# A change to a kernel

A Trainium2 kernel in Tile for eight cores. Each change is traced through the code before it is run; then its result is given, and at the end why.

## The reference

~~~python
import numpy as np
import jax
import jax.numpy as jnp
def _softmax(x, axis=-1):
    return jax.nn.softmax(x, axis=axis)
def _gelu(x):
    return jax.nn.gelu(x, approximate=True)
def _silu(x):
    return jax.nn.silu(x)
def _sigmoid(x):
    return jax.nn.sigmoid(x)
def _layernorm(x, axis=-1, eps=1e-05):
    m = jnp.mean(x, axis=axis, keepdims=True)
    v = jnp.var(x, axis=axis, keepdims=True)
    return (x - m) / jnp.sqrt(v + eps)
def _scatter_add(tgt, idx, src, axis=0):
    return tgt.at[idx].add(src)
def _segment_sum(src, seg, n):
    return jax.ops.segment_sum(src, seg, n)
kernel_name = 'mk_adj_preln_d1_adj_r2_91aaea'
def setup_float32(seed: int=0):
    np.random.seed(seed)
    _w = jnp.asarray
    def _rec_inputs():
        import jax
        import jax.numpy as jnp
        _gk = jax.random.key(0)
        x = 7.22e-05 + 1 * jax.random.normal(jax.random.fold_in(_gk, 1), (32, 256, 128), jnp.float32)
        _w = (1.0 + jnp.arange(256, dtype=jnp.float32)) ** (-0.5)
        _w = _w / _w.mean()
        _pij = jnp.clip(0.0078125 * _w[:, None] * _w[None, :], 0.0, 1.0)
        _a = jax.random.uniform(jax.random.fold_in(_gk, 2), (32, 256, 256)) < _pij
        _a = jnp.logical_or(_a, jnp.swapaxes(_a, -1, -2))
        _a = jnp.logical_or(_a, jnp.eye(256, dtype=bool))
        _af = _a.astype(jnp.float32)
        adj = _af
        return (x, adj)
    x, adj = _rec_inputs()
    def _L0_gnn_setup():
        import jax, jax.numpy as jnp
        import numpy as np
        from jax import lax
        DIM = 128
        EPS = 1e-05
        def _bn(h, g, b, m, v):
            scale = g / jnp.sqrt(v + EPS)
            return h * scale[None, :, None] + (b - m * scale)[None, :, None]
        def _conv1d(h, w, pad):
            return lax.conv_general_dilated(h, w, window_strides=(1,), padding=[(pad, pad)], dimension_numbers=('NCH', 'OIH', 'NCH'))
        key = jax.random.key(0)
        ks = jax.random.split(key, 16)
        bs, n, d = (16, 1024, DIM)
        s = 0.05
        return {'x': jax.random.normal(ks[0], (bs, n, d), jnp.float32), 'mask': jnp.ones((bs, n, n), jnp.float32), 'w_se': jax.random.normal(ks[1], (3, d), jnp.float32) * s, 'b_se': jnp.zeros((3,), jnp.float32), 'conv1_w': jax.random.normal(ks[2], (d, d, 1), jnp.float32) * s, 'bn1_g': jnp.ones((d,), jnp.float32), 'bn1_b': jnp.zeros((d,), jnp.float32), 'bn1_m': jnp.zeros((d,), jnp.float32), 'bn1_v': jnp.ones((d,), jnp.float32), 'conv2_w': jax.random.normal(ks[3], (d, d, 17), jnp.float32) * s, 'bn2_g': jnp.ones((d,), jnp.float32), 'bn2_b': jnp.zeros((d,), jnp.float32), 'bn2_m': jnp.zeros((d,), jnp.float32), 'bn2_v': jnp.ones((d,), jnp.float32), 'w_msg': jax.random.normal(ks[4], (d, d), jnp.float32) * s, 'b_msg': jnp.zeros((d,), jnp.float32), 'w_ih': jax.random.normal(ks[5], (3 * d, 2 * d), jnp.float32) * s, 'b_ih': jnp.zeros((3 * d,), jnp.float32), 'w_hh': jax.random.normal(ks[6], (3 * d, d), jnp.float32) * s, 'b_hh': jnp.zeros((3 * d,), jnp.float32)}
    _L0_gnn_all = _L0_gnn_setup()
    _L0_gnn_in = {k: v for k, v in _L0_gnn_all.items() if k in ('w_se', 'b_se', 'conv1_w', 'bn1_g', 'bn1_b', 'bn1_m', 'bn1_v', 'conv2_w', 'bn2_g', 'bn2_b', 'bn2_m', 'bn2_v', 'w_msg', 'b_msg', 'w_ih', 'b_ih', 'w_hh', 'b_hh')}
    del _L0_gnn_all
    return {'x': x, 'adj': adj, 'L0_gnn_w_se': _L0_gnn_in['w_se'], 'L0_gnn_b_se': _L0_gnn_in['b_se'], 'L0_gnn_conv1_w': _L0_gnn_in['conv1_w'], 'L0_gnn_bn1_g': _L0_gnn_in['bn1_g'], 'L0_gnn_bn1_b': _L0_gnn_in['bn1_b'], 'L0_gnn_bn1_m': _L0_gnn_in['bn1_m'], 'L0_gnn_bn1_v': _L0_gnn_in['bn1_v'], 'L0_gnn_conv2_w': _L0_gnn_in['conv2_w'], 'L0_gnn_bn2_g': _L0_gnn_in['bn2_g'], 'L0_gnn_bn2_b': _L0_gnn_in['bn2_b'], 'L0_gnn_bn2_m': _L0_gnn_in['bn2_m'], 'L0_gnn_bn2_v': _L0_gnn_in['bn2_v'], 'L0_gnn_w_msg': _L0_gnn_in['w_msg'], 'L0_gnn_b_msg': _L0_gnn_in['b_msg'], 'L0_gnn_w_ih': _L0_gnn_in['w_ih'], 'L0_gnn_b_ih': _L0_gnn_in['b_ih'], 'L0_gnn_w_hh': _L0_gnn_in['w_hh'], 'L0_gnn_b_hh': _L0_gnn_in['b_hh']}
def reference_float32(x, adj, L0_gnn_w_se, L0_gnn_b_se, L0_gnn_conv1_w, L0_gnn_bn1_g, L0_gnn_bn1_b, L0_gnn_bn1_m, L0_gnn_bn1_v, L0_gnn_conv2_w, L0_gnn_bn2_g, L0_gnn_bn2_b, L0_gnn_bn2_m, L0_gnn_bn2_v, L0_gnn_w_msg, L0_gnn_b_msg, L0_gnn_w_ih, L0_gnn_b_ih, L0_gnn_w_hh, L0_gnn_b_hh):
    import jax
    import jax.numpy as jnp
    def _L0_gnn_ref(x, mask, w_se, b_se, conv1_w, bn1_g, bn1_b, bn1_m, bn1_v, conv2_w, bn2_g, bn2_b, bn2_m, bn2_v, w_msg, b_msg, w_ih, b_ih, w_hh, b_hh):
        import jax, jax.numpy as jnp
        import numpy as np
        from jax import lax
        DIM = 128
        EPS = 1e-05
        def _bn(h, g, b, m, v):
            scale = g / jnp.sqrt(v + EPS)
            return h * scale[None, :, None] + (b - m * scale)[None, :, None]
        def _conv1d(h, w, pad):
            return lax.conv_general_dilated(h, w, window_strides=(1,), padding=[(pad, pad)], dimension_numbers=('NCH', 'OIH', 'NCH'))
        d = x.shape[-1]
        xc = jnp.transpose(x, (0, 2, 1))
        h = _bn(_conv1d(xc, conv1_w, 0), bn1_g, bn1_b, bn1_m, bn1_v)
        h = jax.nn.relu(h)
        h = _bn(_conv1d(h, conv2_w, 8), bn2_g, bn2_b, bn2_m, bn2_v)
        x_conv = jnp.transpose(jax.nn.relu(h + xc), (0, 2, 1))
        s = x @ w_se.T + b_se
        sq = jnp.sum(s * s, axis=-1)
        dist = sq[:, :, None] + sq[:, None, :] - 2.0 * jnp.einsum('bnd,bmd->bnm', s, s)
        A = jnp.exp(-dist) * mask
        msg = jax.nn.relu(x @ w_msg.T + b_msg)
        x_nmp = jnp.einsum('bnm,bmd->bnd', A, msg)
        x_in = jnp.concatenate([x_conv, x_nmp], axis=-1)
        gi = x_in @ w_ih.T + b_ih
        gh = x @ w_hh.T + b_hh
        gi_r, gi_z, gi_n = (gi[..., :d], gi[..., d:2 * d], gi[..., 2 * d:])
        gh_r, gh_z, gh_n = (gh[..., :d], gh[..., d:2 * d], gh[..., 2 * d:])
        r = jax.nn.sigmoid(gi_r + gh_r)
        z = jax.nn.sigmoid(gi_z + gh_z)
        nn_ = jnp.tanh(gi_n + r * gh_n)
        return (1.0 - z) * nn_ + z * x
    h = jnp.maximum(_layernorm(x, axis=-1), 0.0)
    x = x + _L0_gnn_ref(h, adj, L0_gnn_w_se, L0_gnn_b_se, L0_gnn_conv1_w, L0_gnn_bn1_g, L0_gnn_bn1_b, L0_gnn_bn1_m, L0_gnn_bn1_v, L0_gnn_conv2_w, L0_gnn_bn2_g, L0_gnn_bn2_b, L0_gnn_bn2_m, L0_gnn_bn2_v, L0_gnn_w_msg, L0_gnn_b_msg, L0_gnn_w_ih, L0_gnn_b_ih, L0_gnn_w_hh, L0_gnn_b_hh)
    return x
_drawn_inputs = setup_float32
def setup_float32(seed=0):
    import zlib
    import numpy as np
    out = dict(_drawn_inputs(seed))
    spreads = {'L0_gnn_b_se': (0.0, 0.8),
     'L0_gnn_bn1_g': (1.0, 0.6),
     'L0_gnn_bn1_b': (0.0, 0.344),
     'L0_gnn_bn1_m': (0.0, 0.338),
     'L0_gnn_bn1_v': (1.0, 0.6),
     'L0_gnn_bn2_g': (1.0, 0.6),
     'L0_gnn_bn2_b': (0.0, 0.531),
     'L0_gnn_bn2_m': (0.0, 0.512),
     'L0_gnn_bn2_v': (1.0, 0.6),
     'L0_gnn_b_msg': (0.0, 0.1),
     'L0_gnn_b_ih': (0.0, 0.1),
     'L0_gnn_b_hh': (0.0, 0.341)}
    factors = {}
    for name, (base, spread) in spreads.items():
        noise = np.random.default_rng([zlib.crc32(name.encode()), seed]).standard_normal(out[name].shape)
        drawn = base * np.exp(spread * noise) if base else spread * noise
        out[name] = jnp.asarray(drawn.astype(out[name].dtype))
    for name, factor in factors.items():
        out[name] = (out[name] * factor).astype(out[name].dtype)
    return out
def setup_inputs():
    return {k: jnp.asarray(v).astype(jnp.bfloat16) for k, v in setup_float32(0).items()}
def reference(**inputs):
    out = reference_float32(**{k: v.astype(jnp.float32) for k, v in inputs.items()})
    return jax.tree.map(lambda v: v.astype(jnp.bfloat16), out)
~~~

## The kernel

This version passes the check below. Lines that stand in the diff are not repeated here, as marked.

~~~python
# ... lines 1 to 5 stand in the diff
N_CORES = 8
BF = mybir.dt.bfloat16
F32 = mybir.dt.float32
ACT = mybir.ActivationFunctionType
ALU = mybir.AluOpType
EPS = 1e-5
# ... lines 12 to 17 stand in the diff
def kernel(tc, ins, outs):
# ... lines 19 to 24 stand in the diff
        if t is None:
            return ap[:].rearrange("(p o) -> p o", o=1)
# ... lines 27 to 301 stand in the diff
                    def phys(r):
# ... lines 303 to 330 stand in the diff
~~~

## The check

Each version is built for the chip and then run in the instruction-level simulator with its race detector on. The run must end, and the outputs must be finite and agree with the reference within bounds. A version can fail by a data race, a semaphore race, a deadlock, NaN or inf, wrong values, a read of memory that it has not written, or a refusal by the build. The simulator fills memory that was never written with NaN and refuses most reads of bytes that still belong to an earlier tile. Tile gives a tile its slot at its first write; tiles of one tag take their slots in the order in which the code first writes them, while other ready work may be reordered; a deadlock over slots is found when the kernel is built.

## Change 1, to the kernel above

~~~diff
--- before.py
+++ after.py
@@ -1,5 +1,3 @@
-import concourse.bass as bass
-import concourse.tile as tile
 from concourse import mybir
 from concourse.libnrt import logical_to_physical_core_id, PhysicalAddress
 from concourse.replica_groups import get_dma_mask_from_physical
@@ -12,6 +10,7 @@
 NG = 4
 PADW = 272
 TAPS = 17
+ZW = 32
 W8 = ("core_a", "core_b", "hbm")
 def input_shard_spec():
     return {"x": (W8, None, None), "adj": (W8, None, None)}
@@ -19,6 +18,7 @@
     nc = tc.nc
     out = outs[0]
     x, adj = ins["x"], ins["adj"]
+    PE, A, V, G, S = nc.tensor, nc.scalar, nc.vector, nc.gpsimd, nc.sync
     def inp(name):
         return ins["L0_gnn_" + name]
     def col(ap, t=None):
@@ -27,275 +27,337 @@
         return ap[:].rearrange("(t p) -> p t", p=128)
     with (
         tc.sbuf_pool(name="const", bufs=1) as const,
-        tc.sbuf_pool(name="work", bufs=2) as work,
-        tc.psum_pool(name="trp", bufs=3) as trp,
-        tc.psum_pool(name="mmp", bufs=5) as mmp,
+        tc.psum_pool(name="psum", bufs=8) as psum,
+        tc.manual_schedule(),
     ):
-        ident = const.tile([128, 128], BF, name="ident")
-        hident = const.tile([128, 128], BF, name="hident")
-        ones = const.tile([1, 128], BF, name="ones")
-        x_nat = const.tile([128, NG, 2, 128], BF, name="x_nat")
-        adj_nat = const.tile([128, NG, 2, 256], BF, name="adj_nat")
-        w2n = const.tile([128, 128, TAPS], BF, name="w2n")
-        w2s = const.tile([128, 128, TAPS], BF, name="w2s")
-        w2t = const.tile([128, TAPS, 128], BF, name="w2t")
-        wsm = const.tile([128, 2, 128], BF, name="wsm")
-        wse = const.tile([3, 128], BF, name="wse")
-        wsmt = const.tile([128, 3, 128], BF, name="wsmt")
-        wih = const.tile([128, 3, 256], BF, name="wih")
-        whh = const.tile([128, 3, 128], BF, name="whh")
-        wiht = const.tile([128, 6, 128], BF, name="wiht")
-        whht = const.tile([128, 3, 128], BF, name="whht")
-        bn = const.tile([128, 4, 2], BF, name="bn")
-        bsd = const.tile([128, 2], F32, name="bsd")
-        bsc = const.tile([128, 2], F32, name="bsc")
-        bsh = const.tile([128, 2], F32, name="bsh")
-        bih = const.tile([128, 3], BF, name="bih")
-        bhh = const.tile([128, 3], BF, name="bhh")
-        brz = const.tile([128, 2], F32, name="brz")
-        bhn = const.tile([128, 1], F32, name="bhn")
-        bnn = const.tile([128, 1], F32, name="bnn")
-        bms = const.tile([1, 131], BF, name="bms")
-        h0 = const.tile([128, NG, PADW], BF, name="h0")
-        h1 = const.tile([128, NG, PADW], BF, name="h1")
-        recv = const.tile([128, N_CORES, NG, 256], BF, name="recv")
+        def sb(shape, name, dt=BF):
+            return const.tile(shape, dt, name=name)
+        def bank(shape, dt=F32):
+            return psum.tile(shape, dt, name="bank", tag="bank")
+        ident = sb([128, 128], "ident")
+        e0 = sb([128, 128], "e0")
+        warm = sb([128, 512], "warm")
+        x_nat = sb([128, NG, 2, 128], "x_nat")
+        adj_nat = sb([128, NG, 2, 256], "adj_nat")
+        w2n = sb([128, 128, TAPS], "w2n")
+        w2s = sb([128, 128, TAPS], "w2s")
+        w2t = sb([128, TAPS, 128], "w2t")
+        wc1 = sb([128, 128], "wc1")
+        wmg = sb([128, 128], "wmg")
+        wse = sb([3, 128], "wse")
+        wc1t = sb([128, 128], "wc1t")
+        wmgt = sb([128, 128], "wmgt")
+        wset = sb([128, 2, 3], "wset")
+        wih = sb([128, 3, 256], "wih")
+        whh = sb([128, 3, 128], "whh")
+        wiht = sb([128, 6, 128], "wiht")
+        whht = sb([128, 3, 128], "whht")
+        bn = [sb([128, 4], "bnp%d" % i) for i in range(2)]
+        rsd = [sb([128, 1], "rsd%d" % i, F32) for i in range(2)]
+        bsc = [sb([128, 1], "bsc%d" % i, F32) for i in range(2)]
+        bsh = [sb([128, 1], "bsh%d" % i, F32) for i in range(2)]
+        bih = sb([128, 3], "bih")
+        bhh = sb([128, 3], "bhh")
+        brz = sb([128, 2], "brz", F32)
+        bhn = sb([128, 1], "bhn", F32)
+        bnn = sb([128, 1], "bnn", F32)
+        bms = sb([128, 131], "bms")
+        junk = sb([1, 8], "junk", F32)
+        eps = sb([128, 1], "eps", F32)
+        h0 = sb([128, NG, PADW], "h0")
+        h1 = sb([128, NG, PADW], "h1")
+        hn = sb([128, NG, 2, 128], "hn")
+        Z = sb([128, 2, (NG + 1) * ZW], "Z")
+        sp = sb([128, 2, NG, 3], "sp", F32)
+        sq = sb([128, 2, NG], "sq", F32)
+        ab = sb([128, 2, 256], "ab")
+        recv = sb([128, N_CORES, NG, 256], "recv")
+        ob = sb([128, NG, 2, 128], "ob")
         def xh(g0):
             return x[g0:g0 + 2].rearrange("g (p c) d -> p g c d", c=2)
         def ah(g0):
             return adj[g0:g0 + 2].rearrange("g (p c) m -> p g c m", c=2)
-        nc.sync.dma_start(x_nat[:, 0:2], xh(0))
-        nc.scalar.dma_start(w2n[:], inp("conv2_w")[:])
-        nc.sync.dma_start(x_nat[:, 2:4], xh(2))
-        nc.sync.dma_start(wsm[:, 0], inp("conv1_w")[:].rearrange("o i k -> o (i k)"))
-        nc.sync.dma_start(wsm[:, 1], inp("w_msg")[:])
-        nc.sync.dma_start(wse[:], inp("w_se")[:])
-        nc.scalar.dma_start(adj_nat[:, 0:2], ah(0))
-        nc.scalar.dma_start(adj_nat[:, 2:4], ah(2))
-        nc.sync.dma_start(wih[:], inp("w_ih")[:].rearrange("(t p) i -> p t i", p=128))
-        nc.sync.dma_start(whh[:], inp("w_hh")[:].rearrange("(t p) i -> p t i", p=128))
-        nc.gpsimd.memset(ident[:], 1.0)
-        nc.gpsimd.affine_select(
+        w2d = inp("conv2_w")
+        S.dma_start(x_nat[:, 0:2], xh(0))
+        A.dma_start(wc1[:], inp("conv1_w")[:].rearrange("o i k -> o (i k)"))
+        S.dma_start(w2n[:, 0:64], w2d[:, 0:64])
+        A.dma_start(bn[1][:, 0:1], col(inp("bn2_v")))
+        S.dma_start(bn[1][:, 1:2], col(inp("bn2_g")))
+        A.dma_start(w2n[:, 64:128], w2d[:, 64:128])
+        S.dma_start(x_nat[:, 2:4], xh(2))
+        S.dma_start(wmg[:], inp("w_msg")[:])
+        S.dma_start(wse[:], inp("w_se")[:])
+        S.dma_start(adj_nat[:, 0:2], ah(0))
+        S.dma_start(adj_nat[:, 2:4], ah(2))
+        S.dma_start(wih[:], inp("w_ih")[:].rearrange("(t p) i -> p t i", p=128))
+        S.dma_start(whh[:], inp("w_hh")[:].rearrange("(t p) i -> p t i", p=128))
+        V.memset(warm[:], 0.0)
+        V.memset(junk[:], 0.0)
+        V.memset(eps[:], EPS)
+        V.memset(ident[:], 1.0)
+        V.memset(e0[:], 0.0)
+        V.memset(e0[0:1, :], 1.0)
+        V.memset(bms[:], 0.0)
+        for t in (h0, h1):
+            V.memset(t[:, :, 0:8], 0.0)
+            V.memset(t[:, :, 264:272], 0.0)
+        V.memset(Z[:], 0.0)
+        zv = Z[:].rearrange("p c (g k) -> p c g k", k=ZW)[:, :, 0:NG]
+        V.memset(zv[:, :, :, 18:20], -1.0)
+        A.activation(junk[:], junk[:], ACT.Sqrt)
+        for k, nm in enumerate("vgmb"):
+            G.dma_start(bn[0][:, k:k + 1], col(inp("bn1_" + nm)))
+        G.affine_select(
             out=ident[:], in_=ident[:], pattern=[[-1, 128]], compare_op=ALU.is_equal,
             fill=0.0, base=0, channel_multiplier=1,
         )
-        for k, nm in enumerate(("v", "g", "m", "b")):
-            for j in (1, 0):
-                nc.gpsimd.dma_start(bn[:, k, j:j + 1], col(inp("bn%d_%s" % (j + 1, nm))))
-        nc.gpsimd.dma_start(bms[:, 0:128], inp("b_msg")[:].rearrange("(o d) -> o d", o=1))
-        nc.gpsimd.dma_start(bms[:, 128:131], inp("b_se")[:].rearrange("(o d) -> o d", o=1))
-        nc.gpsimd.dma_start(bih[:], col(inp("b_ih"), 3))
-        nc.gpsimd.dma_start(bhh[:], col(inp("b_hh"), 3))
-        nc.vector.memset(ones[:], 1.0)
-        for t in (h0, h1):
-            nc.vector.memset(t[:, :, 0:8], 0.0)
-            nc.vector.memset(t[:, :, 264:272], 0.0)
-        nc.scalar.mul(hident[:], ident[:], 0.5)
-        def layer_norm(g0):
-            st = work.tile([128, 4, 6], F32, name="st")
-            mv = work.tile([128, 4, 2], F32, name="mv")
-            sd = work.tile([128, 4], F32, name="sd")
-            rs = work.tile([128, 4], F32, name="rs")
-            hn = work.tile([128, 4, 128], BF, name="hn")
-            xs = x_nat[:, g0:g0 + 2].rearrange("p g c d -> p (g c) d")
+        wps = bank([128, 512])
+        for _ in range(15):
+            PE.matmul(wps[:], warm[:, 0:128], warm[:], start=True, stop=True)
+        def ln_stats(hf):
+            st = sb([128, 4, 6], "st%d" % hf, F32)
+            mv = sb([128, 4, 2], "mv%d" % hf, F32)
+            xs = x_nat[:, 2 * hf:2 * hf + 2].rearrange("p g c d -> p (g c) d")
             for k in range(4):
-                nc.vector.bn_stats(st[:, k], xs[:, k])
+                V.bn_stats(st[:, k], xs[:, k])
             for k in range(4):
-                nc.vector.bn_aggr(mv[:, k], st[:, k])
-            nc.vector.tensor_scalar(sd[:], mv[:, :, 1], EPS, None, ALU.add)
-            nc.scalar.activation(sd[:], sd[:], ACT.Sqrt)
-            nc.vector.reciprocal(rs[:], sd[:])
-            for k in range(4):
-                nc.vector.tensor_scalar(
-                    hn[:, k], xs[:, k], mv[:, k, 0:1], rs[:, k:k + 1], ALU.subtract, ALU.mult
-                )
-            ps = trp.tile([128, 8, 128], BF, name="tr")
-            for k in range(4):
-                nc.tensor.transpose(ps[:, k], hn[:, k], ident[:])
-            nc.scalar.activation(
-                h0[:, g0:g0 + 2, 8:264].rearrange("d g (p c) -> d g c p", c=2),
-                ps[:, 0:4].rearrange("d (g c) p -> d g c p", c=2), ACT.Relu,
-            )
-        layer_norm(0)
-        nc.vector.tensor_scalar(bsd[:], bn[:, 0], EPS, None, ALU.add)
-        nc.scalar.activation(bsd[:], bsd[:], ACT.Sqrt)
-        nc.vector.reciprocal(bsc[:], bsd[:])
-        nc.vector.tensor_tensor(bsc[:], bsc[:], bn[:, 1], ALU.mult)
-        nc.vector.tensor_tensor(bsh[:], bsc[:], bn[:, 2], ALU.mult)
-        nc.vector.tensor_tensor(bsh[:], bn[:, 3], bsh[:], ALU.subtract)
-        nc.vector.tensor_scalar(w2s[:], w2n[:], bsc[:, 1:2], None, ALU.mult)
-        ps = trp.tile([128, 8, 128], BF, name="tr")
-        nc.tensor.transpose(ps[:, 0], wsm[:, 0], ident[:])
-        nc.tensor.transpose(ps[:, 1], wsm[:, 1], ident[:])
-        nc.tensor.transpose(ps[:, 2, 0:4][:, 0:3], wse[:], ident[0:3, 0:3])
-        nc.scalar.copy(wsmt[:, 0:2], ps[:, 0:2])
-        nc.scalar.copy(wsmt[:, 2, 0:3], ps[:, 2, 0:3])
-        layer_norm(2)
-        for k0, k1 in ((0, 6), (6, 12), (12, 17)):
-            ps = trp.tile([128, 8, 128], BF, name="tr")
+                V.bn_aggr(mv[:, k], st[:, k])
+            return mv
+        def ln_rstd(hf, mv):
+            rs = sb([128, 4], "rs%d" % hf, F32)
+            sd = sb([128, 4], "sd%d" % hf, F32)
+            A.activation(sd[:], mv[:, :, 1], ACT.Sqrt, bias=eps[:])
+            V.reciprocal(rs[:], sd[:])
+            return rs
+        def ln_norm(hf, mv, rs, k):
+            V.tensor_scalar(hn[:, 2 * hf + k // 2, k % 2], x_nat[:, 2 * hf + k // 2, k % 2],
+                            mv[:, k, 0:1], rs[:, k:k + 1], ALU.subtract, ALU.mult)
+        def bn_rstd(i):
+            sd = sb([128, 1], "bsd%d" % i, F32)
+            A.activation(sd[:], bn[i][:, 0:1], ACT.Sqrt, bias=eps[:])
+            V.reciprocal(rsd[i][:], sd[:])
+        def bn_scale(i):
+            V.tensor_tensor(bsc[i][:], rsd[i][:], bn[i][:, 1:2], ALU.mult)
+        def bn_shift(i):
+            tmp = sb([128, 1], "bnt%d" % i, F32)
+            V.tensor_tensor(tmp[:], bsc[i][:], bn[i][:, 2:3], ALU.mult)
+            V.tensor_tensor(bsh[i][:], bn[i][:, 3:4], tmp[:], ALU.subtract)
+        def h_tr(ps, g):
+            for c in range(2):
+                PE.transpose(ps[:, g % 2, c], hn[:, g, c], ident[:])
+        def h_relu(ps, g):
+            A.activation(h0[:, g, 8:264].rearrange("d (p c) -> d c p", c=2), ps[:, g % 2], ACT.Relu)
+        mv0 = ln_stats(0)
+        bn_rstd(1)
+        rs0 = ln_rstd(0, mv0)
+        G.dma_start(bms[0:1, 128:131], inp("b_se")[:].rearrange("(o d) -> o d", o=1))
+        G.dma_start(bms[0:1, 0:128], inp("b_msg")[:].rearrange("(o d) -> o d", o=1))
+        bn_scale(1)
+        for k in range(4):
+            ln_norm(0, mv0, rs0, k)
+        V.tensor_scalar(w2s[:, 0:64], w2n[:, 0:64], bsc[1][:], None, ALU.mult)
+        V.tensor_scalar(w2s[:, 64:128], w2n[:, 64:128], bsc[1][:], None, ALU.mult)
+        wt = bank([128, 4, 128], BF)
+        PE.transpose(wt[:, 0], wc1[:], ident[:])
+        V.tensor_copy(wc1t[:], wt[:, 0])
+        hps = bank([128, 2, 2, 128], BF)
+        h_tr(hps, 0)
+        h_relu(hps, 0)
+        h_tr(hps, 1)
+        h_relu(hps, 1)
+        bn_rstd(0)
+        for k, nm in ((2, "m"), (3, "b")):
+            G.dma_start(bn[1][:, k:k + 1], col(inp("bn2_" + nm)))
+        bn_scale(0)
+        bn_shift(0)
+        def conv1(hf):
+            ps = bank([128, 2, 256])
+            PE.matmul(ps[:], wc1t[:], h0[:, 2 * hf:2 * hf + 2, 8:264], start=True, stop=True)
+            A.activation(h1[:, 2 * hf:2 * hf + 2, 8:264], ps[:], ACT.Relu, bias=bsh[0][:], scale=bsc[0][:])
+        def w2_tr(k0, k1):
+            ps = bank([128, 8, 128], BF)
             for k in range(k0, k1):
-                nc.tensor.transpose(ps[:, k - k0], w2s[:, :, k], ident[:])
-            nc.any.tensor_copy(w2t[:, k0:k1], ps[:, 0:k1 - k0])
-        def conv1(g0):
-            ps = mmp.tile([128, 2, 256], F32, name="mm")
-            nc.tensor.matmul(ps[:], wsmt[:, 0], h0[:, g0:g0 + 2, 8:264], start=True, stop=True)
-            nc.scalar.activation(
-                h1[:, g0:g0 + 2, 8:264], ps[:], ACT.Relu, bias=bsh[:, 0:1], scale=bsc[:, 0:1]
-            )
+                PE.transpose(ps[:, k - k0], w2s[:, :, k], ident[:])
+            return ps[:, 0:k1 - k0]
+        pa = w2_tr(0, 6)
+        V.tensor_copy(w2t[:, 0:6], pa)
+        conv1(0)
+        pb = w2_tr(6, 12)
+        V.tensor_copy(w2t[:, 6:12], pb)
+        pc = w2_tr(12, 17)
+        A.copy(w2t[:, 12:17], pc)
+        mv1 = ln_stats(1)
+        rs1 = ln_rstd(1, mv1)
+        A.activation(junk[:], junk[:], ACT.Tanh)
+        G.dma_start(bih[:], col(inp("b_ih"), 3))
+        G.dma_start(bhh[:], col(inp("b_hh"), 3))
+        for k in range(4):
+            ln_norm(1, mv1, rs1, k)
+        PE.transpose(wt[:, 1], wmg[:], ident[:])
+        PE.transpose(wt[:, 2, 0:4][:, 0:3], wse[:], ident[0:3, 0:3])
+        A.copy(wmgt[:], wt[:, 1])
+        for j in range(2):
+            A.copy(wset[:, j], wt[:, 2, 0:3])
+        def mask_tr(hf):
+            mk = bank([128, 2, 2, 2, 128], BF)
+            for g in range(2):
+                a = adj_nat[:, 2 * hf + g].rearrange("p c (q k) -> p c k q", k=2)
+                for mc in range(2):
+                    for c in range(2):
+                        PE.transpose(mk[:, g, mc, c], a[:, c, mc], ident[:])
+            return mk
         def chunk(t, g, c, pad=8):
             return t[:, g, pad:pad + 256].rearrange("d (p c) -> d c p", c=2)[:, c]
-        sAB = [None, None]
-        msg = [None, None]
-        xn = [None, None]
-        xc = [None, None]
-        def structure(hf):
-            g0 = 2 * hf
-            ps = mmp.tile([128, 512], F32, name="mm")
-            sps = ps[:, 0:12].rearrange("p (c g r) -> p c g r", c=2, g=2)
-            for c in range(2):
-                for g in range(2):
-                    nc.tensor.matmul(sps[:, c, g], chunk(h0, g0 + g, c), wsmt[:, 2, 0:3],
-                                     start=True, stop=False)
-                    nc.tensor.matmul(sps[:, c, g], ones[:], bms[:, 128:131],
-                                     start=False, stop=True)
-            s = work.tile([128, 2, 2, 3], F32, name="s")
-            nc.scalar.copy(s[:], sps)
-            A = work.tile([128, 2, 2, 32], BF, name="A")
-            B = work.tile([128, 2, 2, 32], BF, name="B")
-            p = work.tile([128, 2, 2, 3], F32, name="p")
-            q = work.tile([128, 2, 2], F32, name="q")
-            e = nc.gpsimd
-            e.memset(A[:], 0.0)
-            e.memset(B[:], 0.0)
-            e.memset(A[:, :, :, 12:14], -1.0)
-            e.memset(B[:, :, :, 14:16], 1.0)
-            e.tensor_copy(B[:, :, :, 0:3], s[:])
-            e.tensor_copy(B[:, :, :, 6:9], s[:])
-            e.tensor_tensor(B[:, :, :, 3:6], s[:], B[:, :, :, 0:3], ALU.subtract)
-            e.tensor_copy(B[:, :, :, 9:12], B[:, :, :, 3:6])
-            e.tensor_scalar(A[:, :, :, 0:3], B[:, :, :, 0:3], 2.0, None, ALU.mult)
-            e.tensor_scalar(A[:, :, :, 3:6], B[:, :, :, 0:3], 2.0, None, ALU.mult)
-            e.tensor_scalar(A[:, :, :, 6:9], B[:, :, :, 3:6], 2.0, None, ALU.mult)
-            e.tensor_scalar(A[:, :, :, 9:12], B[:, :, :, 3:6], 2.0, None, ALU.mult)
-            e.tensor_tensor(p[:], s[:], s[:], ALU.mult)
-            e.tensor_tensor(q[:], p[:, :, :, 0], p[:, :, :, 1], ALU.add)
-            e.tensor_tensor(q[:], q[:], p[:, :, :, 2], ALU.add)
-            e.tensor_copy(B[:, :, :, 12], q[:])
-            e.tensor_tensor(B[:, :, :, 13], q[:], B[:, :, :, 12], ALU.subtract)
-            e.tensor_scalar(A[:, :, :, 14:16], B[:, :, :, 12:14], -1.0, None, ALU.mult)
-            pt = trp.tile([128, 8, 128], BF, name="tr")
-            for c in range(2):
-                nc.tensor.transpose(pt[0:64, c], A[:, c].rearrange("p g r -> p (g r)"), ident[:])
-                nc.tensor.transpose(pt[0:64, 2 + c], B[:, c].rearrange("p g r -> p (g r)"), ident[:])
-            ab = work.tile([64, 2, 256], BF, name="ab")
-            nc.scalar.copy(ab[:].rearrange("k t n -> k (t n)"),
-                           pt[0:64, 0:4].rearrange("k t n -> k (t n)"))
-            sAB[hf] = ab
-        def messages(hf):
-            g0 = 2 * hf
-            ps = mmp.tile([128, 2, 2, 128], F32, name="mm")
-            m = work.tile([128, 2, 2, 128], BF, name="msg")
+        def conv2_mm(ps, gs, taps):
+            for k in taps:
+                if k < 0:
+                    PE.matmul(ps, ident[:], h0[:, gs, 8:264], start=True, stop=False)
+                else:
+                    PE.matmul(ps, w2t[:, k], h1[:, gs, k:k + 256], start=False, stop=k == TAPS - 1)
+        mk = [None, None]
+        msg = [sb([128, 2, 2, 128], "msg%d" % i) for i in range(2)]
+        def msg_mm(hf):
+            ps = bank([128, 2, 2, 128])
             for g in range(2):
                 for c in range(2):
-                    nc.tensor.matmul(ps[:, g, c], chunk(h0, g0 + g, c), wsmt[:, 1],
-                                     start=True, stop=False)
-                    nc.tensor.matmul(ps[:, g, c], ones[:], bms[:, 0:128], start=False, stop=True)
-            nc.scalar.activation(m[:], ps[:], ACT.Relu)
-            msg[hf] = m
-        def attend(hf):
-            g0 = 2 * hf
-            mk = trp.tile([128, 2, 2, 2, 128], BF, name="tr")
-            for g in range(2):
-                a = adj_nat[:, g0 + g].rearrange("p c (q k) -> p c k q", k=2)
-                for mc in range(2):
-                    for c in range(2):
-                        nc.tensor.transpose(mk[:, g, mc, c], a[:, c, mc], ident[:])
-            ab = sAB[hf]
-            am = work.tile([128, 2, 2, 256], BF, name="am")
-            nps = mmp.tile([128, 2, 256], F32, name="mm")
-            dps = [mmp.tile([128, 2, 256], F32, name="mm") for _ in range(2)]
+                    PE.matmul(ps[:, g, c], chunk(h0, 2 * hf + g, c), wmgt[:], start=g + c == 0, stop=False)
+            PE.matmul(ps[:].rearrange("p g c d -> p (g c) d"), e0[:],
+                      bms[:, 0:128].unsqueeze(1).to_broadcast([128, 4, 128]), start=False, stop=True)
+            A.activation(msg[hf][:], ps[:], ACT.Relu)
+        c2a = bank([128, 2, 256])
+        conv2_mm(c2a[:], slice(0, 2), range(-1, 7))
+        mk[0] = mask_tr(0)
+        hps = bank([128, 2, 2, 128], BF)
+        h_tr(hps, 2)
+        h_relu(hps, 2)
+        h_tr(hps, 3)
+        h_relu(hps, 3)
+        conv2_mm(c2a[:], slice(0, 2), range(7, 14))
+        conv1(1)
+        sps = bank([128, 2, NG, 2, 3])
+        for c in range(2):
+            for g in range(NG):
+                PE.matmul(sps[:, c, g], chunk(h0, g, c), wset[:], start=g + c == 0, stop=False)
+        PE.matmul(sps[:].rearrange("p c g s r -> p (c g s) r"), e0[:],
+                  bms[:, 128:131].unsqueeze(1).to_broadcast([128, 16, 3]), start=False, stop=True)
+        conv2_mm(c2a[:], slice(0, 2), range(14, 17))
+        s6 = sps[:].rearrange("p c g s r -> p c g (s r)")
+        V.tensor_copy(zv[:, :, :, 3:9], s6)
+        A.activation(sp[:], s6[:, :, :, 0:3], ACT.Square, scale=0.5 ** 0.5)
+        V.tensor_tensor(zv[:, :, :, 0:3], s6[:, :, :, 0:3], zv[:, :, :, 3:6], ALU.subtract)
+        V.tensor_reduce(sq[:], sp[:], mybir.AxisListType.X, ALU.add)
+        V.tensor_tensor(zv[:, :, :, 9:12], s6[:, :, :, 0:3], zv[:, :, :, 3:6], ALU.subtract)
+        V.tensor_copy(zv[:, :, :, 15], sq[:])
+        V.tensor_copy(zv[:, :, :, 21], sq[:])
+        V.tensor_tensor(zv[:, :, :, 16], sq[:], zv[:, :, :, 15], ALU.subtract)
+        V.tensor_tensor(zv[:, :, :, 22], sq[:], zv[:, :, :, 15], ALU.subtract)
+        bn_shift(1)
+        xc = sb([128, NG, 256], "xc")
+        A.activation(xc[:, 0:2], c2a[:], ACT.Relu, bias=bsh[1][:])
+        msg_mm(0)
+        mk[1] = mask_tr(1)
+        zp = bank([128, 2, 2, 128], BF)
+        for w in range(2):
+            for c in range(2):
+                PE.transpose(zp[:, w, c], Z[:, c, 3 * w:3 * w + 128], ident[:])
+        V.tensor_copy(ab[:], zp[:].rearrange("k w c p -> k w (c p)"))
+        msg_mm(1)
+        G.tensor_scalar(whh[:, 2], whh[:, 2], 0.5, None, ALU.mult)
+        G.tensor_tensor(brz[:], bih[:, 0:2], bhh[:, 0:2], ALU.add)
+        G.tensor_scalar(brz[:], brz[:], 0.5, None, ALU.mult)
+        G.tensor_scalar(bhn[:], bhh[:, 2:3], 0.5, None, ALU.mult)
+        G.tensor_tensor(bnn[:], bih[:, 2:3], bhn[:], ALU.add)
+        ps = bank([128, 8, 128], BF)
+        for t in range(3):
+            for b in range(2):
+                PE.transpose(ps[:, 2 * t + b], wih[:, t, b * 128:b * 128 + 128], ident[:])
+        V.tensor_copy(wiht[:], ps[:, 0:6])
+        ps = bank([128, 8, 128], BF)
+        for t in range(3):
+            PE.transpose(ps[:, t], whh[:, t], ident[:])
+        V.tensor_copy(whht[:], ps[:, 0:3])
+        ex = sb([128, NG, 2, 256], "ex")
+        am = sb([128, NG, 2, 256], "am")
+        xn = sb([128, NG, 256], "xn")
+        def dist(g):
+            ps = bank([128, 2, 256])
+            r = slice(32 * g, 32 * g + 32)
             for mc in range(2):
-                for g in range(2):
-                    r = slice(32 * g, 32 * g + 32)
-                    nc.tensor.matmul(dps[g][:, mc], ab[r, 0, mc * 128:mc * 128 + 128], ab[r, 1],
-                                     start=True, stop=True)
-            for g in range(2):
-                ex = work.tile([128, 2, 256], BF, name="ex")
-                nc.scalar.activation(ex[:], dps[g][:], ACT.Exp)
-                nc.vector.tensor_tensor(
-                    am[:, g], ex[:], mk[:, g].rearrange("m a c p -> m a (c p)"), ALU.mult)
+                PE.matmul(ps[:, mc], ab[r, 0, mc * 128:mc * 128 + 128], ab[r, 1],
+                          start=True, stop=True)
+            A.activation(ex[:, g], ps[:], ACT.Exp, scale=2.0)
+            V.tensor_tensor(am[:, g], ex[:, g], mk[g // 2][:, g % 2].rearrange("m a c p -> m a (c p)"), ALU.mult)
+        def nmp(hf):
+            ps = bank([128, 2, 256])
             for g in range(2):
                 for mc in range(2):
-                    nc.tensor.matmul(nps[:, g], msg[hf][:, g, mc], am[:, g, mc],
-                                     start=mc == 0, stop=mc == 1)
-            xn[hf] = work.tile([128, 2, 256], BF, name="xn")
-            nc.vector.tensor_copy(xn[hf][:].rearrange("d g (p c) -> d g c p", c=2),
-                                  nps[:].rearrange("d g (c p) -> d g c p", c=2))
-        def conv2(hf):
-            g0 = 2 * hf
-            ps = mmp.tile([128, 2, 256], F32, name="mm")
-            nc.tensor.matmul(ps[:], ident[:], h0[:, g0:g0 + 2, 8:264], start=True, stop=False)
-            for k in range(TAPS):
-                nc.tensor.matmul(ps[:], w2t[:, k], h1[:, g0:g0 + 2, k:k + 256],
-                                 start=False, stop=k == TAPS - 1)
-            xc[hf] = work.tile([128, 2, 256], BF, name="xc")
-            nc.scalar.activation(xc[hf][:], ps[:], ACT.Relu, bias=bsh[:, 1:2])
-        ob = [const.tile([128, 2, 256], BF, name="ob%d" % i) for i in range(2)]
-        def gru(hf):
-            g0 = 2 * hf
-            hh = h0[:, g0:g0 + 2, 8:264]
-            def gate(t):
-                ps = mmp.tile([128, 2, 256], F32, name="mm")
-                nc.tensor.matmul(ps[:], whht[:, t], hh, start=True, stop=False)
-                nc.tensor.matmul(ps[:], wiht[:, 2 * t + 1], xn[hf][:], start=False, stop=False)
-                nc.tensor.matmul(ps[:], wiht[:, 2 * t], xc[hf][:], start=False, stop=t < 2)
-                return ps
-            p2 = mmp.tile([128, 2, 256], F32, name="mm")
-            nc.tensor.matmul(p2[:], whht[:, 2], hh, start=True, stop=True)
-            rp = gate(0)
-            tr = work.tile([128, 2, 256], BF, name="tr_")
-            nc.scalar.activation(tr[:], rp[:], ACT.Tanh, bias=brz[:, 0:1], scale=0.5)
-            zp = gate(1)
-            np_ = gate(2)
-            q = work.tile([128, 2, 256], BF, name="q_")
-            nc.vector.scalar_tensor_tensor(q[:], p2[:], bhn[:], tr[:], ALU.add, ALU.mult)
-            nc.tensor.matmul(np_[:], ident[:], q[:], start=False, stop=True)
-            tz = work.tile([128, 2, 256], BF, name="tz")
-            nc.scalar.activation(tz[:], zp[:], ACT.Tanh, bias=brz[:, 1:2], scale=0.5)
-            nn = work.tile([128, 2, 256], BF, name="nn")
-            nc.scalar.activation(nn[:], np_[:], ACT.Tanh, bias=bnn[:])
-            d = work.tile([128, 2, 256], BF, name="d_")
-            nc.vector.tensor_tensor(d[:], hh, nn[:], ALU.subtract)
-            e = work.tile([128, 2, 256], BF, name="e_")
-            nc.vector.scalar_tensor_tensor(e[:], tz[:], 1.0, d[:], ALU.add, ALU.mult)
-            po = mmp.tile([128, 2, 2, 128], F32, name="mm")
-            for g in range(2):
+                    PE.matmul(ps[:, g], msg[hf][:, g, mc], am[:, 2 * hf + g, mc],
+                              start=mc == 0, stop=mc == 1)
+            V.tensor_copy(xn[:, 2 * hf:2 * hf + 2].rearrange("d g (p c) -> d g c p", c=2),
+                          ps[:].rearrange("d g (c p) -> d g c p", c=2))
+        def gru_pre(gs):
+            n = gs.stop - gs.start
+            hh = h0[:, gs, 8:264]
+            p = [bank([128, n, 256]) for _ in range(4)]
+            PE.matmul(p[3][:], whht[:, 2], hh, start=True, stop=True)
+            for t in range(2):
+                PE.matmul(p[t][:], whht[:, t], hh, start=True, stop=False)
+                PE.matmul(p[t][:], wiht[:, 2 * t + 1], xn[:, gs], start=False, stop=False)
+            PE.matmul(p[2][:], whht[:, 2], hh, start=True, stop=False)
+            PE.matmul(p[2][:], wiht[:, 5], xn[:, gs], start=False, stop=False)
+            return p
+        def gru_main(gs, p, nm):
+            n = gs.stop - gs.start
+            hh = h0[:, gs, 8:264]
+            rp, zp, np_, p2 = p
+            def t_(name):
+                return sb([128, n, 256], name + nm)
+            PE.matmul(rp[:], wiht[:, 0], xc[:, gs], start=False, stop=True)
+            tr = t_("tr")
+            A.activation(tr[:], rp[:], ACT.Tanh, bias=brz[:, 0:1], scale=0.5)
+            PE.matmul(np_[:], wiht[:, 4], xc[:, gs], start=False, stop=False)
+            PE.matmul(zp[:], wiht[:, 2], xc[:, gs], start=False, stop=True)
+            q = t_("q")
+            V.scalar_tensor_tensor(q[:], p2[:], bhn[:], tr[:], ALU.add, ALU.mult)
+            tz = t_("tz")
+            A.activation(tz[:], zp[:], ACT.Tanh, bias=brz[:, 1:2], scale=0.5)
+            return rp, tz, np_, q
+        def gru_mid(gs, np_, q, nm):
+            n = gs.stop - gs.start
+            PE.matmul(np_[:], ident[:], q[:], start=False, stop=True)
+            nn = sb([128, n, 256], "nn" + nm)
+            A.activation(nn[:], np_[:], ACT.Tanh, bias=bnn[:])
+            return nn
+        def gru_post(gs, tz, nn, nm):
+            n = gs.stop - gs.start
+            hh = h0[:, gs, 8:264]
+            zc = sb([128, n, 256], "zc" + nm)
+            V.tensor_scalar(zc[:], tz[:], 0.5, 0.5, ALU.mult, ALU.add)
+            d = sb([128, n, 256], "d" + nm)
+            V.tensor_tensor(d[:], hh, nn[:], ALU.subtract)
+            e = sb([128, n, 256], "e" + nm)
+            V.tensor_tensor(e[:], zc[:], d[:], ALU.mult)
+            f = sb([128, n, 256], "f" + nm)
+            V.tensor_tensor(f[:], nn[:], e[:], ALU.add)
+            return f
+        def gru_out(gs, f):
+            n = gs.stop - gs.start
+            po = bank([128, n, 2, 128], BF)
+            for g in range(n):
                 for c in range(2):
-                    nc.tensor.matmul(po[:, g, c], chunk(nn, g, c, 0), ident[:], start=True, stop=False)
-                    nc.tensor.matmul(po[:, g, c], chunk(e, g, c, 0), hident[:], start=False, stop=True)
-            nc.vector.tensor_tensor(ob[hf][:].rearrange("p g (c d) -> p g c d", c=2), po[:],
-                                    x_nat[:, g0:g0 + 2], ALU.add)
-        conv1(0)
-        structure(0)
-        conv1(2)
-        structure(1)
-        messages(0)
-        messages(1)
-        nc.gpsimd.tensor_scalar(whh[:, 2], whh[:, 2], 0.5, None, ALU.mult)
-        ps = trp.tile([128, 8, 128], BF, name="tr")
-        for t in range(3):
-            for b in range(2):
-                nc.tensor.transpose(ps[:, 2 * t + b], wih[:, t, b * 128:b * 128 + 128], ident[:])
-        nc.any.tensor_copy(wiht[:], ps[:, 0:6])
-        ps = trp.tile([128, 8, 128], BF, name="tr")
-        for t in range(3):
-            nc.tensor.transpose(ps[:, t], whh[:, t], ident[:])
-        nc.any.tensor_copy(whht[:], ps[:, 0:3])
-        nc.gpsimd.tensor_tensor(brz[:], bih[:, 0:2], bhh[:, 0:2], ALU.add)
-        nc.gpsimd.tensor_scalar(brz[:], brz[:], 0.5, None, ALU.mult)
-        nc.gpsimd.tensor_scalar(bhn[:], bhh[:, 2:3], 0.5, None, ALU.mult)
-        nc.gpsimd.tensor_tensor(bnn[:], bih[:, 2:3], bhn[:], ALU.add)
-        with tc.collective(replica_groups=[list(range(N_CORES))], shared_outs=[recv[:]], sems=2) as cc:
-            def exchange(hf):
+                    PE.transpose(po[:, g, c], chunk(f, g, c, 0), ident[:])
+            V.tensor_tensor(ob[:, gs], po[:], x_nat[:, gs], ALU.add)
+        P0, P2, P3 = slice(0, 2), slice(2, 3), slice(3, 4)
+        for g in range(2):
+            dist(g)
+        c2b = bank([128, 1, 256])
+        conv2_mm(c2b[:], P2, range(-1, 9))
+        nmp(0)
+        conv2_mm(c2b[:], P2, range(9, 17))
+        A.activation(xc[:, P2], c2b[:], ACT.Relu, bias=bsh[1][:])
+        with tc.collective(replica_groups=[list(range(N_CORES))], shared_outs=[recv[:]], sems=3) as cc:
+            def exchange(i, gs):
+                n = gs.stop - gs.start
                 for arm in tc.SwitchCoreId([mybir.EngineType.Pool, mybir.EngineType.SP]):
                     rank = arm.logical % N_CORES
                     base = arm.logical - rank
@@ -303,28 +365,47 @@
                         return logical_to_physical_core_id(base + r, arm.node_id_4)
                     def mask(r):
                         return get_dma_mask_from_physical(phys(r), phys(0))
-                    gs = slice(2 * hf, 2 * hf + 2)
+                    rv = recv[:].rearrange("p r g k -> p g r k")
                     if rank:
                         to = PhysicalAddress.from_phys(phys(0), node_id=arm.node_id_4)
                         assert to.rid == arm.pa.rid
                         cc.remote_dma(
-                            recv[:, rank, gs], ob[hf][:], remote_sem=cc.sems[hf],
+                            recv[:, rank, gs], ob[:, gs].rearrange("p g c d -> p g (c d)"),
+                            remote_sem=cc.sems[i],
                             pid=to.pnc, routing_id=to.rid, dma_engine_mask=mask(rank),
                         )
                     else:
                         total = sum(bin(mask(r)).count("1") for r in range(1, N_CORES))
                         o = out[:].rearrange("(r g) (p c) d -> g p r (c d)", g=NG, c=2)
-                        for g in range(2):
-                            nc.sync.dma_start(o[2 * hf + g][:, 0], ob[hf][:, g])
+                        for g in range(gs.start, gs.stop):
+                            nc.sync.dma_start(o[g][:, 0], ob[:, g].rearrange("p c d -> p (c d)"))
                         cc.wait_entry_barrier(synchronizes=[recv[:, :, gs]])
-                        cc.wait_inc(cc.sems[hf], total, acquire=[recv[:, :, gs]])
-                        for g in range(2):
-                            nc.sync.dma_start(o[2 * hf + g][:, 1:], recv[:, 1:, 2 * hf + g])
-            conv2(0)
-            attend(0)
-            conv2(1)
-            gru(0)
-            exchange(0)
-            attend(1)
-            gru(1)
-            exchange(1)
+                        cc.wait_inc(cc.sems[i], total, acquire=[recv[:, :, gs]])
+                        for g in range(gs.start, gs.stop):
+                            nc.sync.dma_start(o[g][:, 1:], recv[:, 1:, g])
+            p = gru_pre(P0)
+            _, tz, np_, q = gru_main(P0, p, "a")
+            for g in range(2, 4):
+                dist(g)
+            nn = gru_mid(P0, np_, q, "a")
+            f = gru_post(P0, tz, nn, "a")
+            c2c = bank([128, 1, 256])
+            conv2_mm(c2c[:], P3, range(-1, 8))
+            gru_out(P0, f)
+            nmp(1)
+            exchange(0, P0)
+            p = gru_pre(P2)
+            _, tz, np_, q = gru_main(P2, p, "b")
+            conv2_mm(c2c[:], P3, range(8, 14))
+            nn = gru_mid(P2, np_, q, "b")
+            f = gru_post(P2, tz, nn, "b")
+            conv2_mm(c2c[:], P3, range(14, 17))
+            A.activation(xc[:, P3], c2c[:], ACT.Relu, bias=bsh[1][:])
+            gru_out(P2, f)
+            exchange(1, P2)
+            p = gru_pre(P3)
+            _, tz, np_, q = gru_main(P3, p, "c")
+            nn = gru_mid(P3, np_, q, "c")
+            f = gru_post(P3, tz, nn, "c")
+            gru_out(P3, f)
+            exchange(2, P3)
~~~

### Trace

1. The hunks, in order.
- Imports: `bass` and `tile` dropped; `ZW = 32` added; aliases `PE, A, V, G, S`.
- Pools: `work`, `trp` and `mmp` go. One `psum` pool has `bufs=8` and a single tag `"bank"`; `tc.manual_schedule()` is entered.
- Tiles: all SBUF tiles move to `const` with their own names. New ones include `e0`, `warm`, `junk`, `eps`, `Z`, `sp`, `sq` and an `ab` on 128 partitions, and per-layer `bn`, `bsc`, `bsh`.
- Loads: `w2n` splits into halves 0:64 and 64:128; the `bn` columns are spread over queues.
- Warm-up: 15 matmuls into `wps`. Layer norm takes `bias=eps[:]`.
- Structure: A and B become two windows of `Z`, offset by 3 columns.
- Biases: the K=1 `ones` matmuls become K=128 `e0` matmuls over a broadcast.
- GRU: split in four parts and run for graphs 0:2, 2:3 and 3:4. The output leaves by BF transposes.
- Exchange: three exchanges, `sems=3`, `ob` one tile.

2. Removed names. No printed line uses `bass.` or `tile.` as a module. `ones`, `hident`, `wsm` and `wsmt` have no remaining use. The trailing `t_` helper calls `sb`, whose names become `tra`, `trb`, `trc` and so on. The before-code already put two live tiles `ob0`, `ob1` in the `bufs=1` const pool, told apart by name only, so named tiles get separate space. `ea`, `da`, `fa`, `qa` collide with nothing (`e0`, `eps`, `ex` differ). Closed.

3. PSUM slots: can a ninth bank be first-written while eight are still needed later in the code? Walking in order:
- `wps` ends with its last matmul. `wt` lives from the `wc1` transpose to `A.copy(wset[:, j], ...)`. Beside it come `hps`, `pa`, the conv1 bank, `pb` and `pc`, each with its last reader soon after. At the peak `wt` plus all of these is at most 7, and in code order only 2.
- Then `c2a`, `mk[0]`, the second `hps`, the conv1(1) bank and `sps`: at most 5.
- Then `mk[0]`, `mk[1]`, `zp`, the msg banks and the two weight banks. Each of the latter has its reader straight after it.
- `dist(0)`, `dist(1)`, `c2b` and the `nmp(0)` bank stand beside `mk[1]`.
- `gru_pre(P0)` takes 4 beside `mk[1]`, making 5. `dist(2)` and `dist(3)` come after `tr`, `q` and `tz` are traced, so `np_`, `mk[1]` and one or two distance banks remain.
- `gru_pre(P2)` takes 4 beside `c2c`: 5. `gru_pre(P3)` takes 4.
No first write depends on a reader placed later in the code. Slots close without a cycle.

4. Bank sizes. `mk` is 2·2·2·128·2 B = 2048 B. `msg_mm` is 4·128·4 = 2048 B. `warm` gives 512 fp32 = 2048 B. `sps` is 48 fp32 = 192 B. None exceeds one bank.

5. Accumulation flags. In `msg_mm`, `start=g + c == 0` holds only for the first of four column blocks. The Trainium skill's PSUM page says that `first_mm` clears the bits of the whole bank on the quadrants written, and that later matmuls overwrite where the bit is clear and add where it is set. Blocks (0,1), (1,0), (1,1) therefore overwrite. The final `e0` matmul covers all 512 columns with bits set and adds. For `sps`, `g + c == 0` is true only at c=0, g=0; trips (0,1) and (1,0) give 1, and the last (1,3) gives 4. All 48 columns are written before the bias adds. In `nmp` the second group's start comes after the first group's stop in issue order, and it clears bits, not data. The interleaved `c2a`, `c2b` and `c2c` groups each own their bank. Closed.

6. Bias values. `e0` is zero except row 0, which is one, so `e0.T @ bms` yields `bms[0, n]` on every output row. `V.memset(bms[:], 0.0)` covers rows 1 to 127, and the two G DMAs write row 0, columns 128:131 and 0:128, before either use. No NaN can enter through 0·NaN.

7. Z. Is Z[k]·Z'[k+3], summed over k = 0..31, minus half the distance? Columns: 0:3 lo, 3:6 hi, 6:9 hi, 9:12 lo, 15 qhi, 16 qlo, 18:20 -1, 21 qhi, 22 qlo, others 0.
- k=0..2: lo·hi'. k=3..5: hi·hi'. k=6..8: hi·lo'. k=9..11: lo·Z'[12..14] = 0.
- k=12..14: 0. k=15: qhi·(-1). k=16: qlo·(-1). k=17: 0.
- k=18: -1·q'hi. k=19: -1·q'lo. k=21, 22: times Z'[24], Z'[25] = 0.
- k=29..31: 0 times the next group's finite lo.
With `Square, scale=0.5 ** 0.5`, q = |s|²/2. The sum is s·s' - q - q', and `scale=2.0` in Exp gives -dist. The dropped lo·lo' is about 2^-16 relative. The last window, 3:131, ends inside 160, and group 4 is zeroed by `V.memset(Z[:], 0.0)`. Correct.

8. Distance operands. `ab[r]` starts at partitions 0, 32, 64, 96 with K=32. The tensor engine page allows row positions 0/32/64/96. Could different row tiles meet in one bank? Each `dist(g)` has its own bank, and reuse waits for the Exp that reads it. Both `mc` writes inside a bank share a row tile. Closed.

9. Operand legality. `V.tensor_tensor(zv..., s6, zv...)`, `q` from `p2` and `tr`, `am` from `ex` and `mk`, and `ob` from `po` and `x_nat` each have one PSUM input. GpSimd touches only SBUF. The `po` transposes are BF with 128-element unit-step runs into a BF bank. The positional order in `V.tensor_reduce(sq[:], sp[:], mybir.AxisListType.X, ALU.add)` and `.to_broadcast` are builder matters not shown; the output is fp32.

10. Who writes before each read? `bn[1]` columns 0, 1 precede `bn_scale(1)`; columns 2, 3 precede `bn_shift(1)`, which precedes the first `bias=bsh[1][:]`. `bn[0]` is filled in order v, g, m, b, matching indices 0..3. `h0` for graphs 2, 3 is written before `conv1(1)` and before the `sps` loop. `xc[:, P2]` and `xc[:, P3]` precede their `gru_main`. `whh[:, 2]` is halved before its transpose. The padding of `h1` is zeroed at 0:8 and 264:272, and tap 16 reads 16:272. All covered.

11. GRU algebra. `p2` = gh/2 without bias; `np_` = gh/2 + gi + (p2+bhn)·tr, with `bnn` = b_ih + b_hh/2: this equals gi + r·gh. `zc` = 0.5·tz + 0.5 = z, and f = nn + z(h - nn). Rounding f to bf16 adds about 2^-9 relative, comparable with the bf16 output.

12. Shared banks between engines. `h_relu(hps, 0)` reads the bank that `h_tr(hps, 1)` then writes, and Scalar and Vector both read `sps`. These are accesses to one tile, and Tile serialises same-bank accesses of two engines; the manual order does not remove that.

13. Exchange. Sizes: `recv[:, rank, gs]` is [128, n, 256] and so is `ob[:, gs]` rearranged. Index i = 0, 1, 2 uses a separate semaphore each; `total` is formed from the masks, independent of n. Rank 0 writes its own rows, waits, then copies `recv[:, 1:, g]` for g in gs: 0, 1, then 2, then 3. Senders do not wait on rank 0's later exchanges, so there is no wait cycle. `rv` is unused. `ob` slices are disjoint, so later `gru_out` writes do not meet earlier sends.

14. Weighing. The riskiest access is the overlapping-window `Z` into `ab[r]`, closed by the zeroed `Z` and step 7's products; next is the shared-start `sps` group, closed by step 5. What remains open is builder acceptance of the new calls and row position 96. The forecast is a pass.

Verdict before the run: it passes the check (chance of passing: 83 in 100).

### Result

The version passed the check.

## Why change 1 passed

A near version gave wrong values:

~~~text
AssertionError: relative error 5.141995e-02 > 2e-2
assert 0.0514199513580821 < 0.02
~~~

From that version to this one:

~~~diff
--- before.py
+++ after.py
@@ -304,5 +304,6 @@
                 PE.matmul(p[t][:], whht[:, t], hh, start=True, stop=False)
                 PE.matmul(p[t][:], wiht[:, 2 * t + 1], xn[:, gs], start=False, stop=False)
-            PE.matmul(p[2][:], wiht[:, 5], xn[:, gs], start=True, stop=False)
+            PE.matmul(p[2][:], whht[:, 2], hh, start=True, stop=False)
+            PE.matmul(p[2][:], wiht[:, 5], xn[:, gs], start=False, stop=False)
             return p
         def gru_main(gs, p, nm):
~~~

The place where the near version broke is the candidate gate's bank, `p[2]`. `whh[:, 2]` is halved by `G.tensor_scalar(whh[:, 2], whh[:, 2], 0.5, None, ALU.mult)`, and the gate is rebuilt as tanh(gi + gh/2 + tr·gh/2), where r = (1 + tr)/2. So gh/2 is needed twice: in `p2` (`p[3]`), to be multiplied by `tr`, and once more, alone, inside `np_`. The line that supplies the second copy is `PE.matmul(p[2][:], whht[:, 2], hh, start=True, stop=False)`, with `wiht[:, 5]` then adding under `start=False`.

The near version opened `p[2]` with `wiht[:, 5]` and never added `whht[:, 2]`. Its argument was gi + b_hh/2 + tr·(gh/2), which lacks the matrix part of gh/2. The bias half survived through `bnn`. Every value stays finite and every byte is written, so the only sign is the message: relative error 5.141995e-02 against 2e-2. The deciding rule is this algebra, read from the code and the reference; no chip rule enters. The near version's fault is arithmetic and would give the same wrong gate on a chip (not run).

The trace in hindsight. The forecast was right. Step 11 decided it: it expands `np_` as "gh/2 + gi + (p2+bhn)·tr" and adds `bnn`, which is the identity the near version broke. It did not quote the added matmul itself.

Step 3's counts hold: in code order `gru_pre(P0)` beside `mk[1]` and `gru_pre(P2)` beside `c2c` each make 5, and its largest count is 7 of 8 banks. Its line on `dist(0)` and `dist(1)` leaves out `mk[0]`, which both still read; with it that line names six banks.

Step 1 miscounts the GRU: it is split in five functions, `gru_pre`, `gru_main`, `gru_mid`, `gru_post` and `gru_out`, not four parts. Step 13's "waits" is loose: `cc.wait_inc` by default holds no engine, and rank 0's later accesses to `recv[:, :, gs]`, here the copies to `out`, wait for the count. Neither slip changes the forecast.

Step 4's 2048 B and 192 B, and step 7's products, recount correctly.

The pass settles step 9's and step 14's doubts about builder acceptance and row position 96 in the simulator. Step 12 rested on Tile's behaviour under manual order, unprinted.

To carry over. When a gate is rewritten from sigmoid to tanh with halved weights, expand the sum and check that every use of the halved product, alone and multiplied, is still supplied, here by its own matmul.
